# A change to a kernel

A Trainium2 kernel in raw Bass. Each change is traced through the code before it is run; then its result is given, and at the end why.

## The inputs

From the reference program:

~~~python
kernel_name = 'mk_flamingo_gated_d4_seqx_r8_df3f8c'
~~~

The reference program's inputs, by name, type and shape:

~~~text
x: float32 [4, 256, 128]
ctx_1024: float32 [4, 64, 128]
mask_BxS2_ik0: int32 [4, 64]
g_xattn: float32 [4]
g_ffn: float32 [4]
L0_xattn_Wq: float32 [128, 128]
L0_xattn_bq: float32 [128]
L0_xattn_Wk: float32 [128, 128]
L0_xattn_bk: float32 [128]
L0_xattn_Wv: float32 [128, 128]
L0_xattn_bv: float32 [128]
L0_xattn_Wp: float32 [128, 128]
L0_xattn_bp: float32 [128]
L0_ffn_router_weight: float32 [64, 128]
L0_ffn_expert_bias: float32 [64]
L0_ffn_w1: float32 [64, 128, 64]
L0_ffn_w2: float32 [64, 64, 128]
L0_ffn_sw1: float32 [256, 128]
L0_ffn_sw2: float32 [128, 256]
L1_xattn_w_q: float32 [128, 128]
L1_xattn_w_k: float32 [128, 128]
L1_xattn_w_v: float32 [128, 128]
L1_xattn_w_o: float32 [128, 128]
L1_ffn_sim_matrix: float32 [128, 16]
L1_ffn_gates: float32 [16]
L1_ffn_q_proj: float32 [16, 128, 64]
L1_ffn_k_proj: float32 [16, 128, 64]
L1_ffn_v_proj: float32 [16, 128, 64]
L1_ffn_o_proj: float32 [16, 64, 128]
L2_xattn_Wq: float32 [128, 128]
L2_xattn_Wk: float32 [128, 128]
L2_xattn_Wv: float32 [128, 128]
L2_xattn_Wo: float32 [128, 128]
L2_ffn_Wr: float32 [128, 8]
L2_ffn_br: float32 [8]
L2_ffn_W1: float32 [8, 128, 512]
L2_ffn_b1: float32 [8, 512]
L2_ffn_W2: float32 [8, 512, 128]
L2_ffn_b2: float32 [8, 128]
L3_xattn_Wq: float32 [1024, 128]
L3_xattn_Wk: float32 [256, 128]
L3_xattn_Wv: float32 [256, 128]
L3_xattn_Wo: float32 [128, 1024]
L3_ffn_w_gate: int32 [384, 128]
L3_ffn_w_up: int32 [384, 128]
L3_ffn_w_down: int32 [128, 384]
~~~

## The kernel

This version passes the check below. Parts that the changes do not touch are left out, as marked.

~~~python
from contextlib import ExitStack
import numpy as np
import concourse.bass as bass
from concourse import mybir
F32 = mybir.dt.float32
F32R = mybir.dt.float32r
I32 = mybir.dt.int32
ALU = mybir.AluOpType
ACT = mybir.ActivationFunctionType
AX = mybir.AxisListType
P = 128
B, T, C = 4, 256, 128
NT = B * T // P
# ... lines 14 to 19 left out
E1, D1 = 16, 64
E2, K2, HID2 = 8, 2, 512
# ... lines 22 to 46 left out
def flamingo_blocks(nc, packed, ints, out):
    ctx = ExitStack()
    with ctx:
# ... lines 50 to 74 left out
        def w(name):
            return where[name]
        X = w("x").rearrange("p (t c) -> p t c", c=C)
        ident = w("ident")
        row0 = w("rows0").rearrange("p (k c) -> p k c", c=C)
        hm = w("headmask")
        ones = sb("ones", [P, P])
# ... lines 82 to 86 left out
        hN = sb("ln_h", [P, NT, C])
        hT = sb("hT", [P, B * T])
        att, att_r = twice("attention", [P, 3 * B * T])
        qT, oT = att[:, 0:B * T], att[:, 2 * B * T:]
        O = att[:, B * T:2 * B * T].rearrange("p (t c) -> p t c", c=C)
        gain = sb("tanh_gain", [P, 8])
# ... lines 93 to 122 left out
        simn = sb("sim_n", [P, E1])
# ... lines 124 to 151 left out
        hThi, hTlo = att_r[:, 0:B * T], att_r[:, B * T:2 * B * T]
# ... lines 153 to 166 left out
        PT5 = att[:].rearrange("p (t n) -> p t n", t=NT)
# ... lines 168 to 175 left out
        PS = ctx.enter_context(nc.psum_tensor("banks", [P, 8, 512], F32))
# ... lines 177 to 192 left out
        sig = {n: sem(n) for n in names}
        block = ctx.enter_context(nc.Block())
        HALF = 512
        STEPS1 = (E0 * HID0 + SH0) // P
        GATED1 = E0 * HID0 // P
# ... lines 198 to 208 stand in the diff
        SCALE = {2: D ** -0.5, 4: D ** -0.5, 6: D3 ** -0.5}
        OUT = {0: 0, 1: B, 2: 2 * B, 4: 3 * B, 5: 4 * B, 7: 5 * B}
        GRP = [(0, 3), (3, 6), (6, 8)]
        def heads(ap, d=D):
# ... lines 213 to 218 stand in the diff
        def _(sp):
            for pk in ["first", "attn", "moe0a", "moe0b", "mix", "moe2"]:
                sp.dma_start(ctx_in[pk], packed[pk]).then_inc(load[pk], 16)
            sp.dma_start(ipk[:], ints).then_inc(load_ints, 16)
            sp.wait_ge(sig["hg_used"], 2 * STEPS1)
# ... lines 224 to 227 left out
            sp.wait_ge(sig["mix_used"], B * E1 // 4)
            n = spans(GQA)[1]
            sp.dma_start(w2place[:, 0:n], packed["gqa"]).then_inc(load["gqa"], 16)
            for b in range(B):
                sp.wait_ge(sig["resid"], 7 * B + b + 1)
# ... lines 233 to 236 left out
        def _(pool):
# ... lines 238 to 246 left out
            def key_blocks(s):
                k = s // 4
                pool.wait_ge(sig["kT_set"], 1)
# ... lines 250 to 253 left out
            def cast_ints():
# ... lines 255 to 262 left out
                nc.gpsimd.tensor_scalar(fpk[:, 0:a], fpk[:, 0:a], FMIN, None, ALU.mult).then_inc(sig["ints_cast"], 1)
            def low_weights(k):
                a = slice(CUT1[k] * P, CUT1[k + 1] * P)
                for j, (pk, hi) in enumerate((("moe0a", w1hi), ("moe0b", w2hi))):
                    pool.wait_ge(sig["w_hi"], 2 * k + j + 1)
                    tt(low[pk][:, a], ctx_in[pk][:, a], hi[:, a].bitcast(F32), ALU.subtract).then_inc(sig["w_lo"], 1)
# ... lines 269 to 282 stand in the diff
                    pool.wait_ge(sig["hg_used"], i - 2)
# ... lines 284 to 290 left out
            pool.wait_ge(sig["hg_used"], 2 * STEPS1)
# ... lines 292 to 308 left out
        def _(pe):
            mm, tr = nc.tensor.matmul, nc.tensor.transpose
# ... lines 311 to 330 stand in the diff
                for j in range(2):
                    o = bank(6 + j)[:, 0:2 * C]
                    mm(o, ones[0:1, :], row0[0:1, 1:3, :], start=True, stop=False)
# ... lines 334 to 339 left out
            def attn0():
# ... lines 341 to 356 left out
                for b in range(B):
# ... lines 358 to 368 stand in the diff
                    if 1 <= i <= B:
                        b = i - 1
                        pe.wait_ge(sig["q0T_set"], b + 1)
# ... lines 372 to 375 left out
                        for j in range(2):
# ... lines 377 to 405 stand in the diff
                        mm(o, ones[0:1, :], bias, start=True, stop=False)
# ... lines 407 to 414 stand in the diff
                        pe.wait_ge(sig["o_tok"], B)
# ... lines 416 to 429 left out
            def gates_transpose(hf):
                pe.wait_ge(sig["gg_set"], hf + 1)
                pe.wait_ge(sig["resid"], B)
# ... lines 433 to 435 left out
            def experts1():
# ... lines 437 to 439 left out
                pe.wait_ge(sig["oT_set"], B)
                pe.wait_ge(sig["gT_set"], 1)
                def finish(hf):
# ... lines 443 to 449 stand in the diff
                def three(o, wts_, m, hi, lo, first, last):
                    mm(o, wts_[0][:, m, :], hi, start=first, stop=False)
                    mm(o, wts_[0][:, m, :], lo, start=False, stop=False)
                    return mm(o, wts_[1][:, m, :], hi, start=False, stop=last)
                for i in range(2 * STEPS1 + LAG1):
                    if i < 2 * STEPS1:
                        hf, m = divmod(i, STEPS1)
                        t = slice(hf * HALF, (hf + 1) * HALF)
                        if i in CUT1[:-1]:
                            pe.wait_ge(sig["w_lo"], 2 * CUT1.index(i) + 2)
# ... lines 460 to 464 left out
                        if i == 8:
                            pe.wait_ge(sig["resid"], B)
# ... lines 467 to 470 left out
                        if i == SIM1 - 4:
                            pe.wait_ge(sig["sim_sq"], 1)
                            pe.wait_ge(sig["gT_set"], 2)
                            mm(bank(1)[:, 0:E1], ones[:], simsq[:], start=True, stop=True).then_inc(sig["sim_mm"], 1)
                        if i >= 2:
                            pe.wait_ge(sig["h1"], i - 1)
                        three(bank(6 + i % 2), w1, m, hThi[:, t], hTlo[:, t], True, True).then_inc(sig["mA"], 1)
# ... lines 478 to 482 left out
                    if i >= LAG1:
                        v = i - LAG1
                        hf, m = divmod(v, STEPS1)
                        pe.wait_ge(sig["h_lo"], v + 1)
                        three(bank(2 + hf), w2, m, Hhi[v % 3], Hlo[v % 3], m == 0, m == STEPS1 - 1)\
# ... lines 488 to 493 stand in the diff
                t, k = divmod(u, 2)
                n = len(UBANK[s])
                if u >= n:
                    pe.wait_ge(sig["PT_set"], v - n + 1)
# ... lines 498 to 501 left out
            def unit_transpose(s, u):
                v = UBASE[s] + u
                pe.wait_ge(sig["sc_norm"], u + 1) if s == 6 else pe.wait_ge(sig["sc_exp"], v + 1)
                for i in range(4):
                    m = tr(bank(ubank(s, u))[:, i * P:(i + 1) * P], S[:, u % 6, i * P:(i + 1) * P], ident)
# ... lines 507 to 536 stand in the diff
                            a = (4 * q + c) * 18
# ... lines 538 to 562 stand in the diff
                for t in range(NT):
                    m = tr(bank(4 + t // 4)[0:64, (t % 4) * P:(t % 4 + 1) * P], G16[:, t, :], ident)
# ... lines 565 to 592 left out
                for i in range(NT + 3):
# ... lines 594 to 610 left out
                    if i >= 3:
# ... lines 612 to 614 left out
                        if j == 0 and b >= 2:
                            pe.wait_ge(sig["a3_set"], b - 1)
                        for k in range(j + 1):
                            m = mm(bank(2 + b % 2)[:, j * P:(j + 1) * P], v3d[:, b, k, :],
# ... lines 619 to 625 stand in the diff
                        for q in range(2):
                            p = 2 * k + q
# ... lines 628 to 662 stand in the diff
                for t in range(NT):
                    o = bank(2)[:, 256 + t * E2:256 + (t + 1) * E2]
                    if t % 2:
                        mm(o, ones[:], sel[:, t - 1, 0:E2], start=True, stop=False)
# ... lines 667 to 688 left out
                for i in range(E2 * n + 2):
# ... lines 690 to 694 left out
                    if i >= 2:
                        v = i - 2
                        e, k = divmod(v, n)
                        pe.wait_ge(sig["h5_set"], v + 1)
                        if k == 0:
                            pe.wait_ge(sig["d5_set"], NT) if e < 2 else pe.wait_ge(sig["yt_set"], e - 1)
# ... lines 701 to 707 stand in the diff
                        for g, (a, z) in enumerate(GRP):
# ... lines 709 to 732 stand in the diff
                    mm(bank(6 + g % 2), w("wv6")[:, g * P:(g + 1) * P], w("ctx2"), start=True, stop=True)\
# ... lines 734 to 748 left out
                for n in range(B * HK3):
                    b, g = divmod(n, HK3)
                    if n >= 2:
                        pe.wait_ge(sig["vo_set"], n - 1)
# ... lines 753 to 765 stand in the diff
                    if i >= lag + 1:
                        u = i - lag - 1
                        t, q = divmod(u, 2)
# ... lines 769 to 783 stand in the diff
                        got_hT(7, b)
# ... lines 785 to 789 left out
                            .then_inc(sig["gu_mm"], 1)
# ... lines 791 to 797 stand in the diff
                                       w("wd")[:, m * C:(m + 1) * C], start=(m == 0), stop=(m == M3 - 1))
                        q.then_inc(sig["out_ready"], 1)
# ... lines 800 to 805 left out
            attention(4)
            experts5()
            attention6()
            mlp7()
# ... lines 810 to 823 stand in the diff
                if u >= 4:
                    act.wait_ge(sig["pv_mm"], v - 3)
# ... lines 826 to 834 stand in the diff
                            .then_inc(sig["sc_exp"], 1)
# ... lines 836 to 842 left out
            def high_weights(k, j):
# ... lines 844 to 847 left out
                copy(hi[:, a], ctx_in[pk][:, a]).then_inc(sig["w_hi"], 1)
            act.wait_ge(load["first"], 16)
            A(gain[:], w("gain"), ACT.Tanh).then_inc(sig["gain_set"], 1)
            for j in range(2):
                act.wait_ge(sig["k0_sub"], j + 1)
# ... lines 853 to 860 stand in the diff
                    A(O[:, 2 * b:2 * b + 2, :], O[:, 2 * b:2 * b + 2, :], ACT.Exp).then_inc(sig["q0_exp"], 1)
                    spread(b)
# ... lines 863 to 880 stand in the diff
                act.wait_ge(sig["r1_mm"], hf + 1)
# ... lines 882 to 885 left out
            for i in range(2 * STEPS1 + 1):
# ... lines 887 to 891 left out
                if i >= 1:
                    act.wait_ge(sig["hg"], i)
# ... lines 894 to 919 stand in the diff
                act.wait_ge(sig["xe_used"], (b + 1) * E1 // 2)
                copy(qT3[0:D1, b, :], PS[0:D1, 2 + b % 2, 0:T]).then_inc(sig["qkv_set"], 1)
                copy(kT3[0:D1, b, :], PS[D1:2 * D1, 2 + b % 2, 0:T]).then_inc(sig["qkv_set"], 1)
                v = PS[:, 6 + b % 2, 0:2 * D1].rearrange("p (j d) -> p j d", j=2)
                copy(v3d[:, b, :, 0:D1], v).then_inc(sig["qkv_set"], 1)
                copy(v3d[:, b, :, D1:2 * D1], v).then_inc(sig["qkv_set"], 1)
            for i in range(NT + 2):
                if i >= 2:
# ... lines 928 to 932 left out
                    copy(PT3[:, t % 2, 0:(j + 1) * P], PS[:, 6 + t % 2, 0:(j + 1) * P]).then_inc(sig["PT3_set"], 1)
                if i < NT:
                    ks = (i % 2 + 1) * P
# ... lines 936 to 943 stand in the diff
            copy(kT6[:], PS[:, 4, :].rearrange("p (k n) -> p k n", k=2)).then_inc(sig["kT6_set"], 1)
# ... lines 945 to 955 left out
            for b in range(B):
                act.wait_ge(sig["xs_mm"], b + 1)
                copy(XS5[:, :, b * CAP2:(b + 1) * CAP2],
                     PS[:, 4 + b % 2, 0:SL].rearrange("p (e s) -> p e s", e=E2)).then_inc(sig["xs_set"], 1)
            for t in range(NT):
                act.wait_ge(sig["pt5_mm"], t + 1)
                copy(PT5[0:120, t, 0:2 * P], PS[0:120, 6 + t % 2, 0:2 * P])
                copy(PT5[0:80, t, 2 * P:3 * P], PS[0:80, 6 + t % 2, 2 * P:3 * P]).then_inc(sig["pt5_set"], 1)
            n = HID2 // P
            for i in range(E2 * n + 3):
# ... lines 966 to 971 left out
                if i >= 3 and (i - 3) % n == n - 1:
                    e = (i - 3) // n
                    act.wait_ge(sig["h5_used"], (e + 1) * n)
                    A(YT5[:, :, e * CAP2:(e + 1) * CAP2],
                      PS[:, 2 + e % 2, 0:B * CAP2].rearrange("p (b s) -> p b s", b=B), ACT.Identity,
                      bias=w("b2_2")[:, e:e + 1]).then_inc(sig["yt_set"], 1)
            for b in range(B):
# ... lines 979 to 987 stand in the diff
# ... lines 988 to 990 left out
        def _(dve):
            tt, ts, stt = nc.vector.tensor_tensor, nc.vector.tensor_scalar, nc.vector.scalar_tensor_tensor
# ... lines 993 to 1009 left out
            def ln_norm(s, b):
                n = s * B + b
                dve.wait_ge(sig["ln_rstd"], n + 1)
                if s:
                    dve.wait_ge(sig["ln_T"], n - B + 1)
                for j in range(2):
                    t = 2 * b + j
                    ts(hN[:, t, :], X[:, t, :], mv[:, t, 0:1], rstd[:, t:t + 1], ALU.subtract, ALU.mult)\
                        .then_inc(sig["ln_h"], 1)
                if s == 3:
                    dve.wait_ge(sig["ln_h"], 2 * n + 2)
                    for j in range(2):
                        t = 2 * b + j
                        link(nc.vector.tensor_tensor_reduce(junk, hN[:, t, :], hN[:, t, :], 1.0, 0.0, ALU.mult,
                                                            ALU.add, ss[:, t:t + 1]))
            def residual(s, b, o=None, ready=None):
                if (s, b) == (0, 0):
                    dve.wait_ge(sig["gain_set"], 1)
                if ready is None:
                    dve.wait_ge(sig["out_ready"], OUT[s] + b + 1)
                else:
# ... lines 1031 to 1037 stand in the diff
                    ln_stats(s + 1, b)
            def residuals(s, ready=None):
                for i in range(B + 1):
                    if i < B:
                        residual(s, i, ready=None if ready is None else ready(i))
                    if i >= 1 and s < 7:
                        ln_norm(s + 1, i - 1)
            def setup_kv0():
# ... lines 1046 to 1051 left out
                for j in range(2):
# ... lines 1053 to 1056 left out
                    tt(kv, kv, over(red2[:, j, 0:H], D), ALU.mult).then_inc(sig["k0_soft"], 1)
                for b in range(B):
                    dve.wait_ge(sig["kv0_mm"], b + 1)
                    tt(heads(kvb[:, b, 0:C]), heads(PS[:, KV0[b], 0:C]), over(hm, D), ALU.mult)
                    ts(kvb[:, b, C:C + H], hm, PS[:, KV0[b], C:C + 1], None, ALU.mult).then_inc(sig["kvb_set"], 1)
            def values18(s):
                k = s // 4
                dve.wait_ge(sig["v_mm"], k + 1)
                for b in range(B):
# ... lines 1066 to 1070 left out
                    m.then_inc(sig["v18_set"], 1)
            def attn0():
                for i in range(B + 1):
# ... lines 1074 to 1080 left out
                    if i >= 1:
# ... lines 1082 to 1086 left out
                        tt(q, q, over(red2[:, b % 2, :], D), ALU.mult).then_inc(sig["q0_soft"], 1)
                dve.wait_ge(sig["q0_soft"], B)
                values18(2)
                for b in range(B):
# ... lines 1091 to 1094 left out
                    for j in range(2):
                        m = tt(heads(accS[:, 0, j * C:(j + 1) * C]), heads(kvo[:, j, 0:C]), over(r[:, j, :], D), ALU.mult)
                    link(m)
# ... lines 1098 to 1104 stand in the diff
                s_ = sc[:, tiles, :]
                link(ts(s_, s_, 1.0, None, ALU.add))
                link(rcp(s_, s_))
                link(tt(topin[:, :, 2:], s_, w("ebias0").unsqueeze(1).broadcast_to([P, 4, E0]), ALU.add))
# ... lines 1109 to 1137 left out
            def setup_mix():
                dve.wait_ge(load["mix"], 16)
                tt(simsq[:], w("sim"), w("sim"), ALU.mult).then_inc(sig["sim_sq"], 1)
                cp(rows32[:], w("half32")[0:64, :])
            def setup_mix_norms():
                dve.wait_ge(sig["sim_mm"], 1)
                ts(simss[:], PS[:, 1, 0:E1], 1e-24, None, ALU.max).then_inc(sig["sim_ss"], 1)
# ... lines 1145 to 1147 left out
            def setup_mix_end():
                dve.wait_ge(sig["sim_pw"], 1)
                tt(simn[:], w("sim"), siminv[:], ALU.mult).then_inc(sig["sim_set"], 1)
                cp(pair16[:].rearrange("p (e d) -> p e d", d=D1), over(w("half32")[0:64, :], D1))
            def experts1():
                for i in range(2 * STEPS1):
# ... lines 1154 to 1157 left out
                    if m < GATED1:
                        dve.wait_ge(sig["mG"], i // STEPS1 * GATED1 + m + 1)
                        tt(Hg[:, i % 2, :], H1[:, i % 2, :], PS[:, 4 + i % 2, :], ALU.mult).then_inc(sig["hg"], 1)
# ... lines 1161 to 1171 left out
                        setup_mix_norms()
# ... lines 1173 to 1186 stand in the diff
                pv = heads(PS[:, 2 + t % 2, 0:H * (D + 1)], D + 1)
                link(rcp(rden[:, t % 2, :], pv[:, :, D]))
                tt(heads(O[:, t, :]), pv[:, :, 0:D], over(rden[:, t % 2, :], D), ALU.mult).then_inc(sig["pv_out"], 1)
# ... lines 1190 to 1202 left out
            def attention(s):
# ... lines 1204 to 1215 stand in the diff
                dve.wait_ge(sig["l3_mm"], 1)
                dve.wait_ge(sig["ss_pw"], 1)
                l = PS[:, 2, 0:NT * E1].rearrange("p (t e) -> p t e", t=NT)
                link(tt(lg[:], l, over(rn[:], E1), ALU.mult))
# ... lines 1220 to 1234 left out
                tt(lg[:], lg[:], cnt[:].broadcast_to([P, NT, E1]), ALU.subtract).then_inc(sig["l3_sub"], 1)
# ... lines 1236 to 1242 left out
            def mixture3():
# ... lines 1244 to 1277 left out
                for b in range(B):
                    dve.wait_ge(sig["a3_mm"], 2 * b + 2)
                    cp(aT3[:, b, :], PS[:, 2 + b % 2, 0:T]).then_inc(sig["a3_set"], 1)
                dve.wait_ge(sig["a3_set"], B)
                n = E1 // 4
                for i in range(B * n + n):
                    if i < B * n:
# ... lines 1285 to 1289 left out
                        tt(heads(mixT[:, i % 4, :], T), heads(PS[:, 4 + i % 2, :], T), ab, ALU.mult)\
                            .then_inc(sig["mix_set"], 1)
# ... lines 1292 to 1300 stand in the diff
                lps = PS[:, 2, 0:NT * E2].rearrange("p (t e) -> p t e", t=NT)
                link(red_(rs[:], lps, AX.X, ALU.max))
                tt(l8, lps, rs[:].broadcast_to([P, NT, E2]), ALU.subtract).then_inc(sig["r5_sub"], 1)
# ... lines 1304 to 1314 left out
                ts(sel[:, :, 0:E2], rep2[:, :, 6:6 + E2], -BIG, None, ALU.is_equal).then_inc(sig["sel5"], 1)
# ... lines 1316 to 1326 left out
                for t in range(NT):
                    tt(heads(D5[:, t, :], CAP2), over(fb[:, t, 0:E2], CAP2),
                       w("slots2").unsqueeze(1).broadcast_to([P, E2, CAP2]), ALU.is_equal).then_inc(sig["d5_set"], 1)
# ... lines 1330 to 1334 left out
            def attention6():
                lag = 2
                for i in range(UNITS + LAG[6] + 3):
                    if i < UNITS:
                        unit_front(6, i)
                    if lag <= i < UNITS + lag:
# ... lines 1341 to 1344 left out
                        link(red_(rden[:, u % 2, 0:H // 2], heads(S[:, u % 6, :], KEYS), AX.X, ALU.add))
                        rcp(ssum[:, u % 2, :], rden[:, u % 2, 0:H // 2]).then_inc(sig["sc_sum"], 1)
# ... lines 1347 to 1355 stand in the diff
                        b, m = divmod(i, M3)
                        dve.wait_ge(sig["silu7"], i + 1)
                        if m == 0 and b >= 2:
                            dve.wait_ge(sig["out_ready"], OUT[7] + b - 1)
# ... lines 1360 to 1370 left out
            dve.wait_ge(load["first"], 16)
# ... lines 1372 to 1456 left out
~~~

## The check

Each version is built for the chip and then run in the instruction-level simulator with its race detector on. The run must end, and the outputs must be finite and agree with the reference within bounds. A version can fail by a data race, a semaphore race, a deadlock, NaN or inf, wrong values, a read of memory that it has not written, or a refusal by the build. The simulator fills memory that was never written with NaN and refuses most reads of bytes that still belong to an earlier tile.

## Change 1, to the kernel above

~~~diff
--- before.py
+++ after.py
@@ -198,11 +198,14 @@
         ATT = [0, 2, 4]
         KV0 = [3, 4, 5, 7]
         CUT1 = [0, 9, 18, 27, STEPS1]
+        UNITS = 2 * NT
+        MAIN, SIDE = slice(0, 2 * P), slice(2 * P, 4 * P)
+        TURN_O, TURN_P, TURN_R, TURN_N, TURN_T = 9, 10, 11, 12, 13
+        STEPS24 = UNITS - 4 + TURN_T + 1
         GT1 = [6, 1]
         SIM1 = 20
         LAG1 = 3
         FIN = 4
-        UNITS = 2 * NT
         UBASE = {2: 0, 4: UNITS, 6: 2 * UNITS}
         UBANK = {2: [4, 5, 6, 7], 4: [4, 5, 6, 7], 6: [2, 3, 4, 5, 6, 7]}
         LAG = {2: 2, 4: 2, 6: 4}
@@ -213,6 +216,11 @@
             return ap.rearrange("p (h d) -> p h d", d=d)
         def bank(k):
             return PS[:, k, :]
+        def due(i, turn):
+            b, rest = divmod(i - turn, 4)
+            return b if rest == 0 and 0 <= b < B else None
+        def obank(s, b):
+            return {1: b // 2, 3: b, 5: b}.get(s, b % 2)
         def ubank(s, u):
             return UBANK[s][u % len(UBANK[s])]
         @block.sync
@@ -269,14 +277,13 @@
             rsqrt(0)
             key_blocks(2)
             low_weights(0)
-            low_weights(1)
             rsqrt(1)
             for b in range(B):
                 pool.wait_ge(sig["hT"], B + b + 1)
                 a = slice(b * T, (b + 1) * T)
                 tt(hTlo[:, a], hT[:, a], hThi[:, a].bitcast(F32), ALU.subtract).then_inc(sig["hT_lo"], 1)
-            low_weights(2)
-            low_weights(3)
+            for k in (1, 2, 3):
+                low_weights(k)
             for i in range(2 * STEPS1):
                 pool.wait_ge(sig["h_hi"], i + 1)
                 if i >= 3:
@@ -311,20 +318,26 @@
             def h(b, j=None):
                 a = 2 * b * P
                 return hT[:, a:a + 2 * P] if j is None else hT[:, a + j * P:a + (j + 1) * P]
+            def side_free(s, b):
+                n, q = (s * B + b + 2, s) if b < 2 else ((s + 1) * B + b - 2, s + 1)
+                pe.wait_ge(sig["hT"], n + 1)
+                if q in (2, 4):
+                    pe.wait_ge(sig["q_set"], q // 4 * B + (b + 2) % 4 + 1)
             def ln_T(s, b):
                 n = s * B + b
                 pe.wait_ge(sig["ln_h"], 2 * n + 2)
                 if b >= 2:
                     pe.wait_ge(sig["hT"], n - 1)
+                    if s in (2, 4):
+                        pe.wait_ge(sig["q_set"], s // 4 * B + b - 1)
                 for j in range(2):
-                    m = tr(bank(6 + b % 2)[:, j * P:(j + 1) * P], hN[:, 2 * b + j, :], ident)
+                    m = tr(bank(b % 2)[:, SIDE][:, j * P:(j + 1) * P], hN[:, 2 * b + j, :], ident)
                 m.then_inc(sig["ln_T"], 1)
+            def queries(s, b):
+                got_hT(s, b)
+                mm(bank(b % 2)[:, MAIN], w(f"wq{s}"), h(b), start=True, stop=True).then_inc(sig["q_mm"], 1)
             def got_hT(s, b):
                 pe.wait_ge(sig["hT"], s * B + b + 1)
-            def out_free(s, b):
-                n = s * B + b
-                if n >= 2:
-                    pe.wait_ge(sig["resid"], n - 1)
             def setup_kv0():
                 pe.wait_ge(load["first"], 16)
                 pe.wait_ge(sig["consts"], 1)
@@ -358,11 +371,12 @@
                     m = mm(bank(5)[:, b * C:(b + 1) * C], w("ctx2")[:, b * P:(b + 1) * P], w("wv2"),
                            start=True, stop=True)
                 m.then_inc(sig["v_mm"], 1)
-                for i in range(B + 3):
+                for i in range(B + 4):
                     if i < B:
                         b = i
                         pe.wait_ge(sig["q0_soft"], b + 1)
-                        pe.wait_ge(sig["hT"], B) if b < 2 else pe.wait_ge(sig["q0T_set"], b - 1)
+                        if b >= 2:
+                            pe.wait_ge(sig["q0T_set"], b - 1)
                         for j in range(2):
                             m = tr(bank(6 + b % 2)[:, j * P:(j + 1) * P], O[:, 2 * b + j, :], ident)
                         m.then_inc(sig["q0T_mm"], 1)
@@ -377,29 +391,23 @@
                             m = mm(bank(2 + b % 2)[:, j * (C + H):(j + 1) * (C + H)],
                                    qT[:, (2 * b + j) * P:(2 * b + j + 1) * P], kvb[:, b, :], start=True, stop=True)
                         m.then_inc(sig["kvo_mm"], 1)
+                    if i >= 4:
+                        ln_T(1, i - 4)
                     if 2 <= i <= B + 1:
-                        o_transpose(0, i - 2, 4)
-                    if i >= 3:
+                        o_transpose(0, i - 2)
+                    if 3 <= i <= B + 2:
                         o_project(0, i - 3, w("wp0"), row0[0:1, 3, :])
-            def o_transpose(s, b, first):
-                k = ATT.index(s) * B + b
+            def o_transpose(s, b):
                 if s == 0:
                     pe.wait_ge(sig["o_tok"], b + 1)
                 else:
                     pe.wait_ge(sig["pv_out"], (s // 4) * NT + 2 * b + 2)
-                if (s, b) == (0, 0):
-                    pe.wait_ge(sig["kT_set"], 1)
-                if (s, b) == (0, 1):
-                    pe.wait_ge(sig["v18_set"], B)
-                if b >= 2:
-                    pe.wait_ge(sig["oT_set"], k - 1)
+                side_free(s, b)
                 for j in range(2):
-                    m = tr(bank(first + b % 2)[:, j * P:(j + 1) * P], O[:, 2 * b + j, :], ident)
+                    m = tr(bank(b % 2)[:, SIDE][:, j * P:(j + 1) * P], O[:, 2 * b + j, :], ident)
                 m.then_inc(sig["oT_mm"], 1)
             def o_project(s, b, wo, bias=None):
-                k = ATT.index(s) * B + b
-                pe.wait_ge(sig["oT_set"], k + 1)
-                out_free(s, b)
+                pe.wait_ge(sig["oT_set"], ATT.index(s) * B + b + 1)
                 for j in range(2):
                     o = bank(b % 2)[:, j * C:(j + 1) * C]
                     if bias is not None:
@@ -407,8 +415,6 @@
                     m = mm(o, oT[:, (2 * b + j) * P:(2 * b + j + 1) * P], wo, start=bias is None, stop=True)
                 m.then_inc(sig["out_ready"], 1)
             def router1():
-                for b in range(B):
-                    ln_T(1, b)
                 for hf in range(2):
                     for b in (2 * hf, 2 * hf + 1):
                         got_hT(1, b)
@@ -443,7 +449,8 @@
                     pe.wait_ge(sig["acc_evac"], hf + 1)
                     pe.wait_ge(sig["v18_set"], 2 * B)
                     pe.wait_ge(sig["sim_ss"], 1)
-                    pe.wait_ge(sig["resid"], B)
+                    if hf:
+                        pe.wait_ge(sig["q_set"], 2)
                     for j in range(4):
                         m = tr(bank(hf)[:, j * P:(j + 1) * P], accS[:, hf, j * P:(j + 1) * P], ident)
                     m.then_inc(sig["out_ready"], 2)
@@ -488,6 +495,10 @@
                             .then_inc(sig["hg_used"], 1)
                     if i == STEPS1 + LAG1 + FIN:
                         finish(0)
+                    if i in (STEPS1 + LAG1 + FIN + 4, STEPS1 + LAG1 + FIN + 5):
+                        ln_T(2, i - STEPS1 - LAG1 - FIN - 4)
+                    if i in (STEPS1 + LAG1 + FIN + 7, STEPS1 + LAG1 + FIN + 8):
+                        queries(2, i - STEPS1 - LAG1 - FIN - 7)
                 finish(1)
             def unit_scores(s, u):
                 v = UBASE[s] + u
@@ -507,30 +518,25 @@
                 m.then_inc(sig["PT_mm"], 1)
             def attention(s):
                 k = s // 4
-                for i in range(B + 1):
-                    if i < B:
-                        ln_T(s, i)
-                    if i >= 1:
-                        b = i - 1
-                        got_hT(s, b)
-                        if b < 2:
-                            pe.wait_ge(sig["acc_evac"], 2) if s == 2 else pe.wait_ge(sig["a3_set"], B)
-                        else:
-                            pe.wait_ge(sig["q_set"], k * B + b - 1)
-                        mm(bank(2 + b % 2)[:, 0:256], w(f"wq{s}"), h(b), start=True, stop=True).then_inc(sig["q_mm"], 1)
-                pe.wait_ge(sig["q_set"], (k + 1) * B)
                 lag = LAG[s]
-                for i in range(UNITS + lag + 1):
+                for i in range(STEPS24):
+                    if s == 2 and i in (4, 5):
+                        ln_T(2, i - 2)
+                    if s == 2 and i in (6, 7):
+                        queries(2, i - 4)
                     if i < UNITS:
                         if i % 4 == 0:
                             pe.wait_ge(sig["kblk_set"], k * B + i // 4 + 1)
+                            pe.wait_ge(sig["q_set"], k * B + i // 4 + 1)
                         unit_scores(s, i)
                     if lag <= i < UNITS + lag:
                         unit_transpose(s, i - lag)
-                    if i >= lag + 1:
+                    if lag + 1 <= i < UNITS + lag + 1:
                         u = i - lag - 1
                         t, q = divmod(u, 2)
                         pe.wait_ge(sig["PT_set"], UBASE[s] + u + 1)
+                        if u == 0:
+                            pe.wait_ge(sig["acc_evac"], 2) if s == 2 else pe.wait_ge(sig["resid"], 4 * B)
                         if q == 0 and t >= 2:
                             pe.wait_ge(sig["pv_out"], k * NT + t - 1)
                         for c in range(4):
@@ -538,25 +544,21 @@
                             m = mm(bank(2 + t % 2)[:, a:a + 18], PT[:, u % 4, c * P:(c + 1) * P],
                                    v18[s][:, t // 2, a:a + 18], start=True, stop=True)
                         m.then_inc(sig["pv_mm"], 1)
-                for i in range(B + 1):
-                    if i < B:
-                        o_transpose(s, i, 4)
-                    if i >= 1:
-                        o_project(s, i - 1, w(f"wo{s}"))
+                    if due(i, TURN_T) is not None:
+                        ln_T(s + 1, due(i, TURN_T))
+                    if due(i, TURN_O) is not None:
+                        o_transpose(s, due(i, TURN_O))
+                    if due(i, TURN_P) is not None:
+                        o_project(s, due(i, TURN_P), w(f"wo{s}"))
             def mixture3():
                 pe.wait_ge(load["mixw"], 16)
                 pe.wait_ge(sig["sim_set"], 1)
-                for i in range(B + 1):
-                    if i < B:
-                        ln_T(3, i)
-                    if i >= 1:
-                        b = i - 1
-                        got_hT(3, b)
-                        if b == 0:
-                            pe.wait_ge(sig["pv_out"], NT)
-                        for j in range(2):
-                            t = 2 * b + j
-                            m = mm(bank(2)[:, t * E1:(t + 1) * E1], h(b, j), simn[:], start=True, stop=True)
+                pe.wait_ge(sig["pv_out"], NT)
+                for b in range(B):
+                    got_hT(3, b)
+                    for j in range(2):
+                        t = 2 * b + j
+                        m = mm(bank(2)[:, t * E1:(t + 1) * E1], h(b, j), simn[:], start=True, stop=True)
                 m.then_inc(sig["l3_mm"], 1)
                 pe.wait_ge(sig["g3_set"], 1)
                 pe.wait_ge(sig["oT_set"], 2 * B)
@@ -619,7 +621,13 @@
                                    PT3[:, t % 2, k * P:(k + 1) * P], start=(k == 0), stop=(k == j))
                         m.then_inc(sig["a3_mm"], 1)
                 n = E1 // 4
-                for i in range(B * n + 2):
+                for i in range(B * n + 7):
+                    b = due(i, 9)
+                    if b is not None:
+                        ln_T(4, b)
+                    b = due(i, 10)
+                    if b is not None:
+                        queries(4, b)
                     if i < B * n:
                         b, k = divmod(i, n)
                         pe.wait_ge(sig["s3_sub"], NT) if i < 2 else pe.wait_ge(sig["mix_set"], i - 1)
@@ -628,35 +636,32 @@
                             m = mm(bank(4 + i % 2)[:, q * T:(q + 1) * T], pair16[:, p * P:(p + 1) * P],
                                    gT3[:, b * T:(b + 1) * T], start=True, stop=True)
                         m.then_inc(sig["bp_mm"], 1)
-                    if i >= 2:
+                    if 2 <= i < B * n + 2:
                         v = i - 2
                         b, k = divmod(v, n)
                         pe.wait_ge(sig["mix_set"], v + 1)
                         if k == 0:
-                            out_free(3, b)
+                            if b < 2:
+                                side_free(3, b)
+                            pe.wait_ge(sig["a3_set"], B)
                         for q in range(2):
                             p = 2 * k + q
                             for j in range(2):
-                                m = mm(bank(b % 2)[:, j * C:(j + 1) * C],
+                                m = mm(bank(b)[:, j * C:(j + 1) * C],
                                        mixT[:, v % 4, q * T + j * P:q * T + (j + 1) * P],
                                        w("o3")[:, p * C:(p + 1) * C], start=(p == 0 and j == 0),
                                        stop=(p == E1 // 2 - 1), skip_group_check=True)
                         m.then_inc(sig["mix_used"], 1)
             def experts5():
                 pe.wait_ge(load["moe2"], 16)
-                for i in range(B + 1):
-                    if i < B:
-                        ln_T(5, i)
-                    if i >= 1:
-                        b = i - 1
-                        got_hT(5, b)
-                        if b == 0:
-                            pe.wait_ge(sig["pv_out"], 2 * NT)
-                        for j in range(2):
-                            t = 2 * b + j
-                            o = bank(2)[:, t * E2:(t + 1) * E2]
-                            mm(o, ones[0:1, :], row0[0:1, 4, 0:E2], start=True, stop=False)
-                            m = mm(o, h(b, j), w("router2"), start=False, stop=True)
+                pe.wait_ge(sig["pv_out"], 2 * NT)
+                for b in range(B):
+                    got_hT(5, b)
+                    for j in range(2):
+                        t = 2 * b + j
+                        o = bank(2)[:, t * E2:(t + 1) * E2]
+                        mm(o, ones[0:1, :], row0[0:1, 4, 0:E2], start=True, stop=False)
+                        m = mm(o, h(b, j), w("router2"), start=False, stop=True)
                 m.then_inc(sig["r5_mm"], 1)
                 setup6()
                 pe.wait_ge(sig["sel5"], 1)
@@ -701,7 +706,7 @@
                         m = mm(bank(2 + e % 2)[:, 0:N], w2[:, v, :], H5[:, v % 4, :], start=(k == 0),
                                stop=(k == n - 1)).then_inc(sig["h5_used"], 1)
                 pe.wait_ge(sig["yt_set"], E2)
-                for i in range(B + 1):
+                for i in range(B + 3):
                     if i < B:
                         b = i
                         pe.wait_ge(sig["pt5_set"], NT) if b < 2 else pe.wait_ge(sig["y5_set"], b - 1)
@@ -709,24 +714,23 @@
                             m = tr(bank(6 + b % 2)[0:(z - a) * CAP2, g * C:(g + 1) * C],
                                    YT5[:, b, a * CAP2:z * CAP2], ident)
                         m.then_inc(sig["y5T_mm"], 1)
-                    if i >= 1:
+                    if i >= 3:
+                        ln_T(6, i - 3)
+                    if 1 <= i <= B:
                         b = i - 1
                         pe.wait_ge(sig["y5_set"], b + 1)
-                        out_free(5, b)
                         for j in range(2):
                             for g, (a, z) in enumerate(GRP):
                                 r = slice(0, (z - a) * CAP2)
-                                m = mm(bank(b % 2)[:, j * C:(j + 1) * C], PT5[r, 2 * b + j, g * P:(g + 1) * P],
+                                m = mm(bank(b)[:, j * C:(j + 1) * C], PT5[r, 2 * b + j, g * P:(g + 1) * P],
                                        Y5[r, b, g * C:(g + 1) * C], start=(g == 0), stop=(g == 2))
                         m.then_inc(sig["out_ready"], 1)
             def setup6():
                 pe.wait_ge(load["gqa"], 16)
-                pe.wait_ge(sig["oT_set"], 3 * B)
                 for k in range(2):
                     m = mm(bank(4)[:, k * 256:(k + 1) * 256], w("wk6")[:, k * P:(k + 1) * P], w("ctxT"),
                            start=True, stop=True)
                 m.then_inc(sig["kT6_mm"], 1)
-                pe.wait_ge(sig["hT"], 6 * B)
                 for g in range(HK3):
                     if g >= 2:
                         pe.wait_ge(sig["vT6_set"], g - 1)
@@ -753,13 +757,15 @@
                     mm(bank(6 + n % 2)[:, 0:256], vT6[:, g, b * P:(b + 1) * P],
                        w("wo6")[:, 2 * g * C:(2 * g + 2) * C], start=True, stop=True).then_inc(sig["vo_mm"], 1)
             def attention6():
-                for b in range(B):
-                    ln_T(6, b)
-                pe.wait_ge(sig["hT"], 7 * B)
-                pe.wait_ge(sig["yt_set"], E2)
+                pe.wait_ge(sig["resid"], 6 * B)
                 lag = LAG[6]
                 for i in range(UNITS + lag + 1):
+                    b = due(i, LAG[6] + 8)
+                    if b is not None:
+                        ln_T(7, b)
                     if i < UNITS:
+                        if i % 4 == 0:
+                            got_hT(6, i // 4)
                         unit_scores(6, i)
                     if lag <= i < UNITS + lag:
                         unit_transpose(6, i - lag)
@@ -769,15 +775,15 @@
                         b, j = divmod(t, 2)
                         pe.wait_ge(sig["PT_set"], UBASE[6] + u + 1)
                         if j == 0 and q == 0:
-                            out_free(6, b)
+                            side_free(6, b)
                         for c in range(4):
                             m = mm(bank(b % 2)[:, j * C:(j + 1) * C], PT[:, u % 4, c * P:(c + 1) * P],
                                    VO6[:, b, 4 * q + c, :], start=(q == 0 and c == 0), stop=(q == 1 and c == 3))
                         m.then_inc(sig["pv_mm"], 1)
             def mlp7():
                 pe.wait_ge(sig["ints_cast"], 1)
-                for b in range(B):
-                    ln_T(7, b)
+                pe.wait_ge(sig["PT_set"], 3 * UNITS)
+                ln_T(7, B - 1)
                 for i in range(B * M3 + M3):
                     if i < B * M3:
                         b, m = divmod(i, M3)
@@ -791,7 +797,10 @@
                     if i >= M3 and i % M3 == M3 - 1:
                         b = i // M3 - 1
                         pe.wait_ge(sig["h7_set"], M3 * (b + 1))
-                        out_free(7, b)
+                        if b < 2:
+                            side_free(7, b)
+                        else:
+                            pe.wait_ge(sig["resid"], 7 * B + b - 1)
                         for j in range(2):
                             for m in range(M3):
                                 q = mm(bank(b % 2)[:, j * C:(j + 1) * C], H7[:, b % 2, m, j * P:(j + 1) * P],
@@ -810,14 +819,17 @@
         @block.scalar
         def _(act):
             A, copy = nc.scalar.activation, nc.scalar.copy
-            def ln_out(s):
-                for b in range(B):
-                    act.wait_ge(sig["ln_T"], s * B + b + 1)
-                    copy(hT[:, b * 256:(b + 1) * 256], PS[:, 6 + b % 2, 0:256]).then_inc(sig["hT"], 1)
-            def o_out(s, b, first=4):
-                k = ATT.index(s) * B + b
-                act.wait_ge(sig["oT_mm"], k + 1)
-                copy(oT[:, b * 256:(b + 1) * 256], PS[:, first + b % 2, 0:256]).then_inc(sig["oT_set"], 1)
+            def ln_out(s, b):
+                act.wait_ge(sig["ln_T"], s * B + b + 1)
+                if s == 1:
+                    copy(hThi[:, b * 256:(b + 1) * 256], PS[:, b % 2, SIDE]).then_inc(sig["hT_hi"], 1)
+                copy(hT[:, b * 256:(b + 1) * 256], PS[:, b % 2, SIDE]).then_inc(sig["hT"], 1)
+            def q_out(s, b):
+                act.wait_ge(sig["q_mm"], s // 4 * B + b + 1)
+                copy(qT[:, b * 256:(b + 1) * 256], PS[:, b % 2, MAIN]).then_inc(sig["q_set"], 1)
+            def o_out(s, b):
+                act.wait_ge(sig["oT_mm"], ATT.index(s) * B + b + 1)
+                copy(oT[:, b * 256:(b + 1) * 256], PS[:, b % 2, SIDE]).then_inc(sig["oT_set"], 1)
             def unit_out(s, u):
                 v = UBASE[s] + u
                 act.wait_ge(sig["PT_mm"], v + 1)
@@ -826,9 +838,19 @@
                 copy(PT[:, u % 4, :], PS[:, ubank(s, u), :]).then_inc(sig["PT_set"], 1)
             def units(s):
                 lag = LAG[s]
-                for i in range(UNITS + lag):
-                    if i >= lag:
+                for i in range(STEPS24 if s < 6 else UNITS + lag):
+                    if s == 2 and i in (4, 5):
+                        ln_out(2, i - 2)
+                    if s == 2 and i in (6, 7):
+                        q_out(2, i - 4)
+                    if lag <= i < UNITS + lag:
                         unit_out(s, i - lag)
+                    if s < 6 and due(i, TURN_T) is not None:
+                        ln_out(s + 1, due(i, TURN_T))
+                    if s < 6 and due(i, TURN_O) is not None:
+                        o_out(s, due(i, TURN_O))
+                    if s == 6 and due(i, lag + 8) is not None:
+                        ln_out(7, due(i, lag + 8))
                     if i < UNITS:
                         act.wait_ge(sig["sc_sub"], UBASE[s] + i + 1)
                         A(S[:, i % 6, :], S[:, i % 6, :], ACT.Exp, scale=1.0 if s == 4 else SCALE[s])\
@@ -853,8 +875,7 @@
                 A(kk[:, j, :], kk[:, j, :], ACT.Exp).then_inc(sig["k0_exp"], 1)
             for i in range(B + 1):
                 if i < B:
-                    act.wait_ge(sig["ln_T"], i + 1)
-                    copy(hT[:, i * 256:(i + 1) * 256], PS[:, 6 + i % 2, 0:256]).then_inc(sig["hT"], 1)
+                    ln_out(0, i)
                 if i >= 1:
                     b = i - 1
                     act.wait_ge(sig["q0_sub"], b + 1)
@@ -863,18 +884,16 @@
             act.wait_ge(sig["kT_mm"], 1)
             copy(kT[:], PS[:, 4, :].rearrange("p (k n) -> p k n", k=2)).then_inc(sig["kT_set"], 1)
             high_weights(0, 0)
-            for i in range(B + 2):
+            for i in range(B + 4):
                 if i < B:
                     act.wait_ge(sig["q0T_mm"], i + 1)
                     copy(qT[:, i * 256:(i + 1) * 256], PS[:, 6 + i % 2, 0:256]).then_inc(sig["q0T_set"], 1)
-                if i >= 2:
+                if i >= 4:
+                    ln_out(1, i - 4)
+                if 2 <= i < B + 2:
                     o_out(0, i - 2)
                 if i < 5:
                     high_weights((i + 1) // 2, (i + 1) % 2)
-            for b in range(B):
-                act.wait_ge(sig["ln_T"], B + b + 1)
-                copy(hThi[:, b * 256:(b + 1) * 256], PS[:, 6 + b % 2, 0:256]).then_inc(sig["hT_hi"], 1)
-                copy(hT[:, b * 256:(b + 1) * 256], PS[:, 6 + b % 2, 0:256]).then_inc(sig["hT"], 1)
             high_weights(3, 0)
             high_weights(3, 1)
             for hf in range(2):
@@ -894,26 +913,15 @@
                     if i >= 4:
                         act.wait_ge(sig["hg_used"], i - 3)
                     copy(Hhi[(i - 1) % 3], Hg[:, (i - 1) % 2, :]).then_inc(sig["h_hi"], 1)
+                if i in (STEPS1 + LAG1 + FIN + 4, STEPS1 + LAG1 + FIN + 5):
+                    ln_out(2, i - STEPS1 - LAG1 - FIN - 4)
+                if i in (STEPS1 + LAG1 + FIN + 7, STEPS1 + LAG1 + FIN + 8):
+                    q_out(2, i - STEPS1 - LAG1 - FIN - 7)
                 if i == STEPS1 + LAG1 or i == 2 * STEPS1:
                     hf = 0 if i == STEPS1 + LAG1 else 1
                     act.wait_ge(sig["hg_used"], (hf + 1) * STEPS1)
                     copy(accS[:, hf, :], PS[:, 2 + hf, :]).then_inc(sig["acc_evac"], 1)
-            def attention(s):
-                k = s // 4
-                for i in range(B + 2):
-                    if i < B:
-                        n = s * B + i
-                        act.wait_ge(sig["ln_T"], n + 1)
-                        copy(hT[:, i * 256:(i + 1) * 256], PS[:, 6 + i % 2, 0:256]).then_inc(sig["hT"], 1)
-                    if i >= 2:
-                        b = i - 2
-                        act.wait_ge(sig["q_mm"], k * B + b + 1)
-                        copy(qT[:, b * 256:(b + 1) * 256], PS[:, 2 + b % 2, 0:256]).then_inc(sig["q_set"], 1)
-                units(s)
-                for b in range(B):
-                    o_out(s, b)
-            attention(2)
-            ln_out(3)
+            units(2)
             act.wait_ge(sig["l3_sub"], 1)
             A(lg[:], lg[:], ACT.Exp).then_inc(sig["l3_exp"], 1)
             for b in range(B):
@@ -936,8 +944,10 @@
                     act.wait_ge(sig["s3_sub"], i + 1)
                     A(S3[:, i % 4, 0:ks], S3[:, i % 4, 0:ks], ACT.Exp, scale=D1 ** -0.5,
                       accum_out=s3[:, i % 4:i % 4 + 1]).then_inc(sig["s3_exp"], 1)
-            attention(4)
-            ln_out(5)
+            for b in range(B):
+                ln_out(4, b)
+                q_out(4, b)
+            units(4)
             act.wait_ge(sig["r5_sub"], 1)
             A(lg[:, :, 0:E2], lg[:, :, 0:E2], ACT.Exp).then_inc(sig["r5_exp"], 1)
             act.wait_ge(sig["kT6_mm"], 1)
@@ -979,9 +989,10 @@
                 act.wait_ge(sig["y5T_mm"], b + 1)
                 copy(Y5[0:120, b, 0:2 * C], PS[0:120, 6 + b % 2, 0:2 * C])
                 copy(Y5[0:80, b, 2 * C:3 * C], PS[0:80, 6 + b % 2, 2 * C:3 * C]).then_inc(sig["y5_set"], 1)
-            ln_out(6)
+            for b in range(B):
+                ln_out(6, b)
             units(6)
-            ln_out(7)
+            ln_out(7, B - 1)
             for i in range(B * M3):
                 act.wait_ge(sig["gu_mm"], i + 1)
                 if i >= 3:
@@ -1031,7 +1042,7 @@
                     dve.wait_ge(sig[ready[0]], ready[1])
                 x = w("x")[:, 2 * b * C:(2 * b + 2) * C]
                 k = s // 2 + (0 if s % 2 == 0 else 4)
-                stt(x, PS[:, b % 2, 0:2 * C] if o is None else o, gain[:, k:k + 1], x, ALU.mult, ALU.add)\
+                stt(x, PS[:, obank(s, b), 0:2 * C] if o is None else o, gain[:, k:k + 1], x, ALU.mult, ALU.add)\
                     .then_inc(sig["resid"], 1)
                 if s < 7:
                     dve.wait_ge(sig["resid"], s * B + b + 1)
@@ -1098,7 +1109,12 @@
                     o = O[:, 2 * b:2 * b + 2, :].rearrange("p j c -> p (j c)")
                     tt(o, o, accS[:, 0, 0:2 * C], ALU.add).then_inc(sig["o_tok"], 1)
                     dve.wait_ge(sig["o_tok"], b + 1)
-                residuals(0)
+                    if b >= 2:
+                        residual(0, b - 2)
+                        ln_norm(1, b - 2)
+                for b in (2, 3):
+                    residual(0, b)
+                    ln_norm(1, b)
             def choose(hf):
                 dve.wait_ge(sig["r1_exp"], hf + 1)
                 tiles = slice(4 * hf, 4 * hf + 4)
@@ -1173,14 +1189,12 @@
                     if i == SIM1 + 3:
                         setup_mix_end()
                     if i == STEPS1 + 4 + FIN:
-                        half_end(0)
-                half_end(1)
-            def half_end(hf):
-                for j in range(2):
-                    b = 2 * hf + j
-                    residual(1, b, PS[:, hf, j * 256:(j + 1) * 256], ("out_ready", OUT[1] + 2 * hf + 2))
-                for j in range(2):
-                    ln_norm(2, 2 * hf + j)
+                        for b in (0, 1):
+                            half_out(b)
+                        for b in (0, 1):
+                            ln_norm(2, b)
+            def half_out(b):
+                residual(1, b, PS[:, b // 2, (b % 2) * 256:(b % 2 + 1) * 256], ("out_ready", OUT[1] + b // 2 * 2 + 2))
             def normalise(s, t):
                 k = s // 4
                 dve.wait_ge(sig["pv_mm"], UBASE[s] + 2 * t + 2)
@@ -1204,12 +1218,19 @@
                 if s == 4:
                     dve.wait_ge(sig["ints_cast"], 1)
                 lag = LAG[s] + 3
-                for i in range(UNITS + lag):
+                for i in range(STEPS24):
                     if i < UNITS:
                         unit_front(s, i)
-                    if i >= lag and (i - lag) % 2:
+                    if s == 2 and i in (0, 1):
+                        half_out(2 + i)
+                    if s == 2 and i in (2, 3):
+                        ln_norm(2, i)
+                    if lag <= i < UNITS + lag and (i - lag) % 2:
                         normalise(s, (i - lag) // 2)
-                residuals(s)
+                    if due(i, TURN_N) is not None:
+                        ln_norm(s + 1, due(i, TURN_N))
+                    if due(i, TURN_R) is not None:
+                        residual(s, due(i, TURN_R))
             def logits3():
                 link(ts(ss[:], ss[:], 1e-24, None, ALU.max))
                 ts(ss[:], ss[:], 1.0, None, ALU.mult).then_inc(sig["ss_set"], 1)
@@ -1292,9 +1313,7 @@
                     if i >= n and (i + 1) % n == 0:
                         b = i // n - 1
                         residual(3, b, ready=("mix_used", (b + 1) * n))
-                        if b:
-                            ln_norm(4, b - 1)
-                ln_norm(4, B - 1)
+                        ln_norm(4, b)
             def router5():
                 dve.wait_ge(sig["r5_mm"], 1)
                 l8 = lg[:, :, 0:E2]
@@ -1347,9 +1366,7 @@
                     b = i - LAG[6] - 5
                     if b >= 0 and b % 4 == 0:
                         residual(6, b // 4, ready=("pv_mm", UBASE[6] + b + 4))
-                        if b:
-                            ln_norm(7, b // 4 - 1)
-                ln_norm(7, B - 1)
+                        ln_norm(7, b // 4)
             def mlp7():
                 for i in range(B * M3 + M3):
                     if i < B * M3:
~~~

### Trace

1. Hunks, in order.
 - Constants: UNITS moved up; MAIN/SIDE halves, TURN_*, STEPS24 = 16-4+13+1 = 26. Helpers `due` and `obank`.
 - Pool: low_weights(1..3) now follow the hTlo loop.
 - PE helpers: `side_free`, `queries`; `ln_T` moves from banks 6/7 to banks 0/1 SIDE; `out_free` dropped.
 - PE attn0 runs B+4 trips with ln_T(1,b); o_transpose uses SIDE; router1 loses its ln_T.
 - PE experts1: `finish` waits change; ln_T(2,0..1) and queries(2,0..1) enter the loop.
 - PE attention: 26 trips, with projections and ln_T(s+1) inside. mixture3: ln_T(4)/queries(4) inside, outputs in banks 0..3. experts5: outputs in banks 0..3, ln_T(6) inside. setup6 loses two waits. attention6: ln_T(7) inside. mlp7: only ln_T(7,3) is left.
 - ACT: `ln_out(s,b)`, `q_out`, `o_out`, with matching placements.
 - DVE: residuals and norms interleaved to match.

2. Pool reorder. The order k = 0,1,2,3 is kept, so the `w_lo` counts at CUT1 still mean the same blocks. low_weights(1) now follows hT 8, which comes from attn0 on PE and precedes experts1's wait at i=9. No cycle.

3. attn0, trips 4 to 7. PE i=4: `ln_T(1, 0)` needs ln_h 10. DVE at b=2 increments o_tok 3, then runs residual(0,0), whose out_ready 1 came at PE i=3. Then o_transpose(0,2) calls side_free: n=4, hT≥5. ACT i=4 runs ln_out(1,0) before o_out(0,2), the same order. At i=7, ln_T(1,3) needs residual(0,3), projected at i=6. Orders agree.
 Does ACT's early `hThi` write hit live data? hThi and qT share att columns 0:BT. The last kvo matmul (b=3) is issued at PE i=4 before ln_T(1,0), and the Trainium skill's TensorE page says matmuls complete in program order, so ln_T's increment covers those reads. Pool's hTlo block b overwrites O block b only after hT 5+b, behind o_transpose(0,b). Clean. The bank of the first q0 product is in left-out lines, so its meeting with SIDE cannot be judged.

4. experts1. Write S for STEPS1. PE S+7 runs finish(0); DVE S+8 runs half_out(0), half_out(1), then the norms; PE S+11, S+12 run ln_T(2,0), ln_T(2,1); ACT at the same indices runs ln_out. Both reads of bank 0 precede ln_h. Queries at S+14, S+15 write banks 0/1 MAIN after got_hT. q_out writes qT columns 0:512, which alias hThi's first half; the second pass reads 512:1024 only. finish(1) overwrites bank 1 after `pe.wait_ge(sig["q_set"], 2)`. ACT at S+14 needs hg_used S+11, given by PE at S+13. No cycle.

5. attention(2). PE i=4,5 ln_T(2,2..3) need DVE i=2,3 norms, after half_out(2), half_out(3). Scores at i=8 need q_set 3, set at ACT i=6. o_transpose(2,0) at i=9 needs pv_out 2, from DVE i=8 (t=1). Projection at i=10, residual at 11, norm at 12, ln_T(3,0) at 13. DVE's unit_front(12) needs PE trip 12 only. Middle: o_transpose(2,2) at i=17 waits hT 13, produced at ACT i=13. Last: ln_T(3,3) at i=25, ACT i=25 the same, within 26 trips. Counts match on PE, ACT and DVE. Pool's order of rsqrt against key_blocks(4) is in left-out lines.

6. mixture3. Outputs: bank 0 at i=2..5, bank 1 at 6..9, bank 2 at 10..13, bank 3 at 14..17. ln_T(4,b) at 9,13,17,21 and queries at 10,14,18,22; range(23) includes 22. Could a start flag clear an open group? At i=9 bank 1 is open while ln_T goes to bank 0; at 13 bank 2 is open while ln_T goes to bank 1; at 17 bank 3 is open. None shares a bank. ln_T(4,2) waits q_set 5, so bank 0 is drained. ACT drains b = 0..3 for both kinds. attention(4) waits resid 16 before reusing banks 2/3.

7. experts5. Outputs in banks 0..3 follow yt_set and got_hT(5,b). ln_T(6,0) at i=3 needs residual(5,0), (5,1), produced at i=1,2; ln_T(6,2) at i=5 waits hT 25, after ACT's Y5 loop, whose last input y5T comes at i=3. range(7) reaches ln_T(6,3). ACT drains all four by `for b in range(B): ln_out(6, b)`.

8. attention6. LAG[6]=4. PE: `for i in range(UNITS + lag + 1)`, i=0..20, with `due(i, LAG[6] + 8)`, turn 12: i=12 gives b=0, 16 gives b=1, 20 gives b=2. mlp7 adds b=3. PE makes four ln_T(7).
 ACT: `for i in range(STEPS24 if s < 6 else UNITS + lag)` is i=0..19 for s=6. `if s == 6 and due(i, lag + 8) is not None: ln_out(7, due(i, lag + 8))` fires at i=12 (b=0) and i=16 (b=1). i=20 is outside. After the loop stands only `ln_out(7, B - 1)`.
 Is block 2 drained elsewhere? `ln_out` now takes two arguments and its old one-argument calls are removed in the diff; no printed line calls ln_out(7, 2), and an unchanged line could not have used the new signature. The block is dropped.

9. Consequence in numbers. hT stands at 28 after s=6; b=0,1 make it 30. PE ln_T(7,2) at i=20 waits hT 29: passes. ln_T(7,3) waits `hT` n-1 = 30: passes, and ln_T becomes 32. ACT's ln_out(7,3) brings hT to 31, its final value.
 mlp7: got_hT(7,0), (7,1) and (7,2) want 29, 30 and 31: all met, the third by block 3's increment, so PE multiplies block 2's old s=6 contents. Output b=0 calls side_free(7,0): n=30, hT≥31, met. Output b=1, at i=3·M3-1, calls side_free(7,1): n=31, `pe.wait_ge(sig["hT"], n + 1)` wants 32. Nothing is left to increment it. Were that passed, got_hT(7,3) also wants 32.

10. Is a race met earlier on that path? The stale block's last writer, ln_out(6,2), is ordered before PE by got_hT(6,2). All hT increments come from ACT in one order, so the wait at 31 is not met by competing engines. Bank 0 SIDE from ln_T(7,2) is merely unread; the b=0 output to bank 0 is a later PE write. No race shows here.

11. Weighing. Aliasing and bank reuse close where lines are printed; left-out lines leave some small doubt. The lost drain of block 2 in stage 7 is certain on every schedule: hT stops at 31 while PE waits for 32. The stale block would give wrong values, but the run is not expected to end. Forecast: PE hangs in mlp7, then ACT and DVE behind it.

Verdict before the run: it deadlocks (chance of passing: 3 in 100).

### Result

The version deadlocked.

~~~text
DeadlockException: Deadlock detected!
simulate(): machine quiescent with 30 timeline(s) still parked — deadlock:
  Core 0: PE is stuck at I-3026 (Matmult, kernel.py:806): hT (Sem124) is 31 and must be >= 32. Everything found on this core that adds to it has run; ACT I-4119 (TensorCopy, kernel.py:826) is the last in program order.
  Core 0: SP is stuck at I-68 (DMACopy, kernel.py:241): resid (Sem132) is 29 and must be >= 30. DVE I-5884 (TensorScalarPtr, kernel.py:1045) would add 1, but DVE is stuck at it; 2 more instructions would add to it.
  Core 0: DVE is stuck at I-5884 (TensorScalarPtr, kernel.py:1045): out_ready (Sem131) is 21 and must be >= 22. PE I-3031 (Matmult, kernel.py:806) would add 1, but comes 5 instructi
~~~

## Trying a fix

Steps 8 and 9 found it: PE's wait for `hT` 32 at 31 is `side_free(7, 1)`, starved by the missing `ln_out(7, 2)`. DVE's `out_ready` 22 and SP's `resid` 30 queue behind; the message is cut in DVE's line. ACT's loop must reach i=20, PE's trip.

~~~diff
--- before.py
+++ after.py
@@ -839,5 +839,5 @@
             def units(s):
                 lag = LAG[s]
-                for i in range(STEPS24 if s < 6 else UNITS + lag):
+                for i in range(STEPS24 if s < 6 else UNITS + lag + 1):
                     if s == 2 and i in (4, 5):
                         ln_out(2, i - 2)
~~~

Trip 20 on ACT runs only `ln_out(7, 2)`, since the unit copy and the exponential are bounded by their own guards. PE signals it at its trip 20, after `residual(6, 2)` and `ln_norm(7, 2)`, which need `pv_mm` 44 from PE trip 16. `hT` then ends at 32. Bank 0 holds no open group there. The remaining risk is a race in the rest of `mlp7`, whose left-out lines the hang may have hidden; it looks small. Chance of passing: 91 in 100.

The patched version passed the check.

The run confirms that one more ACT trip cures the fault: `ln_out(7, 2)` now copies the block as well as counting it. It was not run on a chip. No overlap and no part of the change is given up. "ACT's loop must reach i=20" is too strong: `ln_out(7, B - 2)` ahead of the closing `ln_out(7, B - 1)` would supply the same copy. The race feared in `mlp7` did not show.

## Why change 1 failed

The deciding rule is in the code: a wait needs its full count, so every block that PE's `ln_T` transposes needs its own copy on ACT. Before the change both sides ran whole loops over B, PE's `ln_T(7, b)` in mlp7 and ACT's `ln_out(7)` after `units(6)`, so no turn test could miss a block. The same increment is absent on a chip, so it would hang there too (not run).

The trace in hindsight. The forecast was right. Steps 8 and 9 decided it, and both hold: the wait that step 9 derived is the one that the message prints. The result settles that the earlier stages end, since the run reached stage 7. The patched version's pass settles, for the simulator, the doubts over bank reuse and aliasing. Step 3 (the bank of the first q0 product) and step 5 (Pool's order of rsqrt) left points open on left-out lines, and the pass answers those for the simulator too.

To carry over. When a drain is moved into another engine's pipelined loop, list the trips at which the turn test fires on both engines, up to each loop's last index, and add up the semaphore to its final wait.
